# A change to a kernel

A Trainium2 kernel in raw Bass. Each change is traced through the code before it is run; then its result is given, and at the end why.

## The inputs

From the reference program:

~~~python
kernel_name = 'mk_vit_tower_cls_d1_tok_img1024_r4_9d7a92'
~~~

The reference program's inputs, by name, type and shape:

~~~text
x: float32 [64, 96, 96, 3]
cls_tok: float32 [1, 1, 256]
L0_tok_W_proj: float32 [256, 768]
L0_tok_b_proj: float32 [256]
L0_tok_pos_emb: float32 [36, 256]
L0_attn_W_qkv: float32 [256, 768]
L0_attn_b_qkv: float32 [768]
L0_attn_W_out: float32 [256, 256]
L0_attn_b_out: float32 [256]
L0_ffn_w1: float32 [1024, 256]
L0_ffn_conv_w: float32 [1024, 1, 3]
L0_ffn_conv_b: float32 [1024]
L0_ffn_w2: float32 [256, 1024]
~~~

## The kernel

This version passes the check below. Parts that the changes do not touch are left out, as marked.

~~~python
from contextlib import ExitStack
import numpy as np
import concourse.bass as bass
from concourse import mybir
F32 = mybir.dt.float32
BF16 = mybir.dt.bfloat16
ALU = mybir.AluOpType
ACT = mybir.ActivationFunctionType
AX = mybir.AxisListType
IMAGES, SIDE, CHANNELS = 64, 96, 3
PATCH = 16
GRID = SIDE // PATCH
TOKENS = GRID * GRID + 1
E = 256
HEADS = 16
DH = E // HEADS
HIDDEN = 1024
PATCH_DIM = PATCH * PATCH * CHANNELS
STRIP = PATCH * CHANNELS
LN_EPS = 1e-5
QUANT_EPS = 1e-5
QUANT_MAX = 127.0
ATTN_SCALE = E ** -0.5
ROUND = 12582912.0
P = 128
GI = 16
GROUPS = IMAGES // GI
GT = GI * TOKENS
HALF = GT // 2
HI = GI // 2
TILES = -(-GT // P)
ROWS = [min(P, GT - t * P) for t in range(TILES)]
BAND = GI * GRID
PC = PATCH_DIM // P
EC = E // P
HC = HIDDEN // P
PAIRS = GI // 2
SPAN = 64 + TOKENS
HH = HEADS // 2
TRI = 3
TK = TRI * TOKENS
NTRI = -(-HEADS // TRI)
DV = DH + 1
PITCH = TOKENS + 1
BANK = 512
XFILLS = 2 * PC
ROUND_ACT = (1, 3, 5)
QFILLS = 8
C_ID, C_ONE = 0, P
C_SUM = 2 * P
C_ALL = C_SUM + HEADS
def triple_start(j):
    return min(TRI * j, HEADS - TRI)
def slot(h):
    return h - triple_start(h // TRI)
def constants():
    c = np.zeros((P, C_ALL), np.float32)
    c[:, C_ID:C_ID + P] = np.eye(P)
    c[:, C_ONE:C_ONE + P] = 1.0
    for h in range(HEADS):
        c[slot(h) * TOKENS:(slot(h) + 1) * TOKENS, C_SUM + h] = 1.0
    return c
PER_GROUP = dict(
# ... lines 64 to 67 left out
    av_filled=PAIRS, rec=PAIRS, o_ready=PAIRS, ot_filled=PAIRS, ot_evac=PAIRS,
    op_filled=TILES, h1=TILES, stats2=TILES, mv2=TILES, var2=TILES, rstd2=TILES, xn2=TILES, am2=TILES,
    clip1=2, inv1=2, sc1=2, q1s=TILES, q1=TILES, q1t_filled=TILES, q1t_evac=TILES, dg1=TILES, rb_filled=TILES,
    rbc=1, g_filled=HC, hs=HC, acc0=HC, acc1=HC, acc2=HC, u=HC, mag=HC, amax=HC, amt_filled=1, am3=2, clip2=1, inv2=1,
    sc2=1, dg2=TILES, sb_filled=TILES, us=HC, q2=HC - len(ROUND_ACT), q2_act=len(ROUND_ACT), us_up=len(ROUND_ACT), y_filled=TILES, out_ready=TILES, out_stored=16 * TILES,
)
CREDIT = dict(out_ready=1, out_stored=1)
def build(nc, x, cls_tok, w_proj, b_proj, pos, w_qkv, b_qkv, w_out, b_out, w1, conv_w, conv_b, w2, consts, out):
    ctx = ExitStack()
    with ctx:
        def sb(name, shape, dt=F32):
            return ctx.enter_context(nc.sbuf_tensor(name, shape, dt))
        def sem(name):
            return ctx.enter_context(nc.semaphore(name))
# ... lines 82 to 92 left out
        cw = sb("cw", [P, HC, 3])
# ... lines 94 to 111 left out
        PTW = NTRI * SPAN
# ... lines 113 to 126 left out
        diag = sb("diag", [P, TILES, P])
        rbc = sb("rbc", [P, GT])
        hs = sb("hs", [P, 2, GI * PITCH + 2])
        acc = sb("acc", [P, 3, GT])
        amax = sb("amax", [P, GT])
        small3 = sb("small3", [P, 4, TILES])
        q2 = sb("q2", [P, HC, GT], BF16)
# ... lines 134 to 140 left out
        ps = ctx.enter_context(nc.psum_tensor("ps", [P, 8 * BANK], F32))
        def bank(b, n=1):
            return ps[:, b * BANK:(b + n) * BANK]
        held = sem("held")
        vscr = nc.dram_tensor("vscr", [GT, E], F32).ap()
        tscr = nc.dram_tensor("tscr", [GT, E], F32).ap()
        S = {name: sem(name) for name in PER_GROUP}
        def upto(name, g, n=None):
            k = PER_GROUP[name]
            return g * k + (k if n is None else n) + CREDIT.get(name, 0)
# ... lines 151 to 160 left out
        def pairs_of(t):
            return -(-(t * P + ROWS[t]) // (2 * TOKENS))
        def mid_order(with_front):
            order = []
            for s in range(PAIRS + 1):
                if s < PAIRS:
                    order += [("scores", s)]
                    if s < 2:
                        order += [("qk_late", 6 + s)]
                order += [("project", t) for t in range(2) if pairs_of(t) + 4 == s]
                order += [(k, s - d) for k, d in (("turn_probs", 1), ("values", 2), ("turn_out", 3)) if s - d >= 0]
                if s == 0:
                    order += [("residual", t) for t in range(TILES)]
            order += [("pixels", 0), ("pixels", 1), ("values", 7), ("project", 2), ("norm2", 0), ("turn_out", 6),
                      ("pixels", 2), ("pixels", 3), ("pixels", 4), ("norm2", 1), ("project", 3), ("pixels", 5),
                      ("pixels", 6), ("turn_out", 7), ("norm2", 2), ("pixels", 7), ("pixels", 8), ("pixels", 9),
                      ("project", 4), ("norm2", 3)]
            return order if with_front else [(k, i) for k, i in order if k not in FRONT_STEPS]
        def back_order(with_front):
            first = range(TILES - 1)
            order = [("load_silu", 0), ("scale1", 0)] + [("diag1", t) for t in first]
            order += [("pixels", 10), ("pixels", 11)] + [("row_scale1", t) for t in first]
            order += [("patch", 0)] + [("quant1", t) for t in first]
            order += [("norm2", 4), ("scale1", 1), ("diag1", 4), ("patch", 1), ("row_scale1", 4), ("quant1", 4),
                      ("rbc", 0), ("embed", 0), ("expand", 0), ("expand", 1), ("embed", 1), ("patch", 2)]
            front = {0: [("embed", 2), ("patch", 3)],
                     1: [("patch", 4), ("embed", 3), ("norm1", 0), ("turn1", 0)],
                     2: [("norm1", 1), ("norm1", 2), ("turn1", 1), ("turn1", 2), ("embed", 4)],
                     3: [("norm1", 3), ("norm1", 4), ("turn1", 3), ("turn1", 4), ("qk", 0)],
                     4: [("qk", 1), ("qk", 2)], 5: [("qk", 3), ("vals", 0)],
                     6: [("vals", 1), ("vals", 2)], 7: [("vals", 3), ("vals", 4)], 8: [("qk", 4)], 9: [("qk", 5)]}
            for c in range(HC + 2):
                if 2 <= c + 1 < HC:
                    order.append(("expand", c + 1))
                if c < HC:
                    order.append(("hidden", c))
                if 0 <= c - 1 < HC:
                    order.append(("conv", c - 1))
                if 0 <= c - 2 < HC:
                    order.append(("absmax", c - 2))
                order += front.get(c, [])
            order += [("turn_max", 0), ("scale2", 0)]
            order += [("diag2", t) for t in range(TILES)] + [("row_scale2", t) for t in range(TILES)]
            order += [("quant2", c) for c in range(HC)] + [("down", c) for c in range(HC)]
            order += [("result", t) for t in range(TILES)]
            return order if with_front else [(k, i) for k, i in order if k not in FRONT_STEPS]
        FRONT_STEPS = {"pixels", "patch", "embed", "norm1", "turn1", "qk", "vals"}
        FRONT0 = [("pixels", i) for i in range(XFILLS)] + [
            ("patch", 0), ("patch", 1), ("embed", 0), ("patch", 2), ("embed", 1), ("norm1", 0), ("turn1", 0),
            ("patch", 3), ("embed", 2), ("norm1", 1), ("turn1", 1), ("patch", 4), ("embed", 3), ("norm1", 2),
            ("turn1", 2), ("embed", 4), ("norm1", 3), ("turn1", 3), ("norm1", 4), ("turn1", 4)]\
            + [("qk", i) for i in range(4)] + [("w_sum", 0), ("w_sum", 1), ("w_scale", 0)]\
            + [("vals", t) for t in range(TILES)] + [("qk", 4), ("qk", 5), ("ternary", 0), ("ternary", 1)]\
            + [("turn_weights", 0)]
        def run(engine, steps):
            def play(order, g):
                for name, i in order:
                    if name in steps:
                        steps[name](g + 1 if name in FRONT_STEPS else g, i)
            play(FRONT0, -1)
            with engine.Fori(0, GROUPS - 1) as g:
                play(mid_order(True) + back_order(True), g)
            play(mid_order(False) + back_order(False), GROUPS - 1)
        QK = [(n, m) for m0 in (2, 0) for n in range(2) for m in (m0, m0 + 1)]
        def taps(c, k):
            return hs[:, c % 2, k:k + GI * PITCH].rearrange("p (b n) -> p b n", b=GI)[:, :, 0:TOKENS]
        def hidden_bank(c):
            return 2 * ((c + 1) % 2)
        def project_at(t):
            return bank([7, 7, 2, 3, 7][t])[:, 0:E]
        def qk_bank(i):
            return bank(4 + i % 2 if i < 4 else 4)
        def down_at(t):
            return bank([6, 7, 5][t // 2])[:, (t % 2) * E:(t % 2 + 1) * E]
        block = ctx.enter_context(nc.Block())
        @block.sync
        def _(sp):
            def load_x(g):
                for wp in range(GRID):
                    sp.dma_start(xr[:, wp, :].rearrange("p (i k) -> p i k", i=PATCH), x_v[g, wp])\
                        .then_inc(S["x_left" if wp < GRID // 2 else "x_right"], 16)
            sp.dma_start(wp_raw, w_proj.rearrange("(m p) k -> p m k", p=P)).then_inc(ld_wp, 16)
            load_x(0)
            sp.wait_ge(tab_sum, 1)
            sp.dma_start(tscr.rearrange("(b n) e -> n b e", n=TOKENS),
                         pt37[:, 0:1, :].to_broadcast([TOKENS, GI, E])).then_inc(tab_stored, 16)
            sp.wait_ge(tab_stored, 16)
            full = (TILES - 1) * P
# ... lines 249 to 280 left out
            def outputs(g):
                for t in range(TILES):
                    sp.wait_ge(S["out_ready"], upto("out_ready", g, t + 1))
                    sp.dma_start(out_v[g, t * P:t * P + ROWS[t]], h1[0:ROWS[t], t, :])\
                        .then_inc(S["out_stored"], 16)
# ... lines 286 to 298 left out
        def _(pool):
            for dst in (mv1[:, :, :], mv2[:, :, :], small2[:, :, :], small3[:, :, :]):
                pool.memset(dst, 1.0).then_inc(cleared, 1)
            pool.memset(patT[:, :, :], 0.0).then_inc(cleared, 1)
            pool.memset(small1[:, 2, :], -0.5).then_inc(cleared, 1)
            pool.memset(hs[:, :, :], 0.0).then_inc(cleared, 1)
            pool.memset(vblk[:, :, :, :], 0.0).then_inc(kb_cleared, 1)
            pool.memset(kb[:, :, :, :, :], 0.0).then_inc(kb_cleared, 1)
            pool.wait_ge(cleared, 7)
            pool.wait_ge(ld_cst, 16)
            pool.wait_ge(kb_cleared, 2)
            pool.tensor_scalar(vblk[:, :, :, DH],
                               cst[0:TK, C_SUM:C_ALL].unsqueeze(1).to_broadcast([TK, GI, HEADS]),
                               1.0, 0.0, ALU.mult, ALU.add).then_inc(vones, 1)
            def rstd1(g, t):
                pool.wait_ge(S["mv1"], upto("mv1", g, t + 1))
                pool.sem_inc(held, 1)
                pool.tensor_scalar(small1[:, 0, t:t + 1], mv1[:, t, 1:2], LN_EPS, 0.0, ALU.add, ALU.add).then_inc(S["var1"], 1)
                pool.wait_ge(S["var1"], upto("var1", g, t + 1))
                pool.tensor_tensor(small1[:, 1, t:t + 1], small1[:, 0, t:t + 1], small1[:, 2, t:t + 1], ALU.pow)\
                    .then_inc(S["rstd1"], 1)
            def residual(g, t):
                r = ROWS[t]
                pool.wait_ge(S["xn1"], upto("xn1", g, t + 1))
                pool.tensor_tensor(h0[0:r, t, :], h0[0:r, t, :], bo[0:r, :], ALU.add).then_inc(S["h0b"], 1)
            def rstd2(g, t):
                pool.wait_ge(S["mv2"], upto("mv2", g, t + 1))
                pool.sem_inc(held, 1)
                pool.tensor_scalar(small2[:, 0, t:t + 1], mv2[:, t, 1:2], LN_EPS, 0.0, ALU.add, ALU.add).then_inc(S["var2"], 1)
                pool.wait_ge(S["var2"], upto("var2", g, t + 1))
                pool.tensor_tensor(small2[:, 1, t:t + 1], small2[:, 0, t:t + 1], small1[:, 2, t:t + 1], ALU.pow)\
                    .then_inc(S["rstd2"], 1)
            pool.wait_ge(ld_small, 16 * 6)
            run(pool, dict(embed=rstd1, residual=residual, project=rstd2))
        @block.scalar
        def _(act):
            act.dma_start(cst[:, :], consts).then_inc(ld_cst, 16)
# ... lines 336 to 343 left out
            act.dma_start(bo[:, :], b_out.rearrange("(a e) -> a e", a=1).to_broadcast([P, E])).then_inc(ld_small, 16)
            act.dma_start(cw[:, :, :], conv_w.rearrange("(c p) a k -> p c (a k)", p=P)).then_inc(ld_small, 16)
            act.dma_start(cb[:, :], conv_b.rearrange("(c p) -> p c", p=P), allow_slow_non_contiguous=True).then_inc(ld_small, 32)
            for k in range(3):
# ... lines 348 to 352 left out
            def pixels(g, f):
                w, c = divmod(f, PC)
                act.wait_ge(S["xt_filled"], upto("xt_filled", g, f + 1))
                dst = patT[:, c, :].rearrange("p (b n) -> p b n", b=GI)[:, :, 1:TOKENS]\
                    .rearrange("p b (h w) -> p w b h", w=GRID)
                act.activation(dst[:, 3 * w:3 * w + 3],
                               bank(4 + f % 2)[:, 0:3 * BAND].rearrange("p (w b h) -> p w b h", w=3, b=GI),
                               ACT.Copy).then_inc(S["xt_evac"], 1)
            def turn1(g, t):
                act.wait_ge(S["xnt_filled"], upto("xnt_filled", g, t + 1))
                r = ROWS[t]
                act.activation(xlnT[:, :, t * P:t * P + r],
                               bank(4 + t % 2)[:, 0:2 * P].rearrange("p (m q) -> p m q", m=2)[:, :, 0:r], ACT.Copy)\
                    .then_inc(S["xnt_evac"], 1)
            def qk(g, i):
                n, m = QK[i]
                act.wait_ge(S["qk_filled"], upto("qk_filled", g, i + 1))
                dst = qT if m < 2 else kT
                act.activation(dst[:, m % 2, n * HALF:(n + 1) * HALF], qk_bank(i)[:, 0:HALF], ACT.Identity,
                               bias=bqk[:, m:m + 1]).then_inc(S["qk_evac"], 1)
            def scores(g, p):
                act.wait_ge(S["sub"], upto("sub", g, p + 1))
                act.activation(probs[0:SPAN, p % 3], probs[0:SPAN, p % 3], ACT.Exp).then_inc(S["probs"], 1)
            def turn_probs(g, p):
                act.wait_ge(S["pt_filled"], upto("pt_filled", g, p + 1))
                if p >= 2:
                    act.wait_ge(S["av_filled"], upto("av_filled", g, p - 1))
                act.activation(pT[0:TK, p % 2].rearrange("p (a j) q -> p a j q", a=2),
                               bank(4, 2)[0:TK].rearrange("p (a c) -> p a c", a=2)[:, :, 0:3 * SPAN]
                               .rearrange("p a (j q) -> p a j q", j=3), ACT.Copy).then_inc(S["pt_evac"], 1)
            def turn_out(g, p):
                act.wait_ge(S["ot_filled"], upto("ot_filled", g, p + 1))
                for i in range(2):
                    col = (2 * p + i) * TOKENS
                    ins = act.activation(oT[:, :, col:col + TOKENS],
                                         bank(7)[:, 0:2 * P].rearrange("p (m q) -> p m q", m=2)
                                         [:, :, 64 * i:64 * i + TOKENS], ACT.Copy)
                ins.then_inc(S["ot_evac"], 1)
# ... lines 391 to 400 left out
            def turn_quant(g, t):
                r = ROWS[t]
                act.wait_ge(S["q1t_filled"], upto("q1t_filled", g, t + 1))
                act.activation(q1T[:, :, t * P:t * P + r],
                               bank(2 + t % 2)[:, 0:P].bitcast(BF16).rearrange("p (m q) -> p m q", m=2)[:, :, 0:r],
                               ACT.Copy).then_inc(S["q1t_evac"], 1)
            def rbc_copy(g, _):
                act.wait_ge(S["rb_filled"], upto("rb_filled", g))
                act.activation(rbc[:, :], bank(0, 2)[:, 0:GT], ACT.Copy).then_inc(S["rbc"], 1)
            def hidden(g, c):
                act.wait_ge(S["hs"], upto("hs", g, c + 1))
                if c >= 3:
                    act.wait_ge(S["amax"], upto("amax", g, c - 2))
                act.activation(acc[:, c % 3].rearrange("p (b n) -> p b n", b=GI), taps(c, 1), ACT.Identity,
                               bias=cb[:, c:c + 1], scale=cw[:, c, 1:2]).then_inc(S["acc0"], 1)
            def conv(g, c):
                act.wait_ge(S["acc2"], upto("acc2", g, c + 1))
                act.activation(u[:, c], acc[:, c % 3], ACT.Silu).then_inc(S["u"], 1)
                act.wait_ge(S["u"], upto("u", g, c + 1))
                act.activation(acc[:, c % 3], u[:, c], ACT.Abs).then_inc(S["mag"], 1)
            def quant2(g, c):
                if c in ROUND_ACT:
                    n = ROUND_ACT.index(c) + 1
                    act.wait_ge(S["us"], upto("us", g, c + 1))
                    act.activation(u[:, c], u[:, c], ACT.Copy, bias=ROUND).then_inc(S["us_up"], 1)
                    act.wait_ge(S["us_up"], upto("us_up", g, n))
                    act.activation(q2[:, c], u[:, c], ACT.Copy, bias=-ROUND).then_inc(S["q2_act"], 1)
            def load_silu(g, _):
                act.activation(wstat[:, 8:9], ident[:, 0:1], ACT.Silu)
            run(act, dict(pixels=pixels, turn1=turn1, qk=qk, qk_late=qk, scores=scores, turn_probs=turn_probs,
                          turn_out=turn_out, load_silu=load_silu, quant1=quant1, rbc=rbc_copy, hidden=hidden,
                          conv=conv, quant2=quant2))
        @block.tensor
        def _(pe):
            def transpose(dst, src):
                n = src.shape[0]
                idt = ident if src.dtype == F32 else identb
                return pe.transpose(dst, src, idt[0:n, 0:n])
            pe.wait_ge(ld_cst, 16)
            pe.wait_ge(ld_wp, 16)
            for k in range(3):
# ... lines 442 to 446 left out
                ins.then_inc(wpt_filled, 1)
            def pixels(g, f):
                w, c = divmod(f, PC)
                if c == 0:
# ... lines 451 to 473 left out
            def turn1(g, t):
                r = ROWS[t]
                pe.wait_ge(S["xn1"], upto("xn1", g, t + 1))
                if t >= 2:
                    pe.wait_ge(S["xnt_evac"], upto("xnt_evac", g, t - 1))
                for m in range(EC):
                    ins = transpose(bank(4 + t % 2)[:, m * P:m * P + r], xn1[0:r, t, m * P:(m + 1) * P])
                ins.then_inc(S["xnt_filled"], 1)
            def qk(g, i):
                n, m = QK[i]
                if i == 0:
                    if isinstance(g, int) and g == 0:
                        pe.wait_ge(ld_w, 32)
                    pe.wait_ge(S["xnt_evac"], upto("xnt_evac", g))
                if i >= 2:
                    pe.wait_ge(S["qk_evac"], upto("qk_evac", g, i - 1 if i < 4 else i))
                for k in range(EC):
                    ins = pe.matmul(qk_bank(i)[:, 0:HALF], wqkv[:, k, m * P:(m + 1) * P],
                                    xlnT[:, k, n * HALF:(n + 1) * HALF], start=(k == 0), stop=(k == EC - 1))
                ins.then_inc(S["qk_filled"], 1)
            def vals(g, t):
                r = ROWS[t]
                if t == 0:
                    pe.wait_ge(S["h0_added"], upto("h0_added", g))
                if t >= 2:
                    pe.wait_ge(S["v_ready"], upto("v_ready", g, t - 1))
                for k in range(EC):
                    ins = pe.matmul(bank(6 + t % 2)[0:r, 0:E], xlnT[:, k, t * P:t * P + r], wqkv[:, k, 2 * E:3 * E],
                                    start=(k == 0), stop=(k == EC - 1))
                ins.then_inc(S["v_filled"], 1)
            def sbank(p):
                return 2 * ((p + 1) % 2)
            def scores(g, p):
                if p == 0:
                    pe.wait_ge(S["qk_evac"], upto("qk_evac", g, 6))
                    pe.wait_ge(S["kb"], upto("kb", g))
                if p == PAIRS // 2:
                    pe.wait_ge(S["qk_evac"], upto("qk_evac", g))
                if p >= 2:
                    pe.wait_ge(S["sub"], upto("sub", g, p - 1))
                for m in range(EC):
                    for i in range(2):
                        img = 2 * p + i
                        w = 64 if i == 0 else TOKENS
                        ins = pe.matmul(bank(sbank(p) + m)[64 * i:64 * i + w, 0:HALF],
                                        qT[:, m, img * TOKENS:img * TOKENS + w],
                                        kb[:, m, img].rearrange("p h k -> p (h k)"), start=True, stop=True)
                ins.then_inc(S["s_filled"], 1)
            def turn_probs(g, p):
                pe.wait_ge(S["probs"], upto("probs", g, p + 1))
                if p == 0:
                    pe.wait_ge(S["qk_evac"], upto("qk_evac", g))
                    pe.wait_ge(S["out_ready"], upto("out_ready", g, 0))
                if p >= 1:
                    pe.wait_ge(S["pt_evac"], upto("pt_evac", g, p))
                flat = probs[:, p % 3].rearrange("p h k -> p (h k)")
                for j in range(NTRI):
                    a = triple_start(j) * TOKENS
                    ins = transpose(bank(4 + j // 3)[0:TK, (j % 3) * SPAN:(j % 3 + 1) * SPAN], flat[0:SPAN, a:a + TK])
                ins.then_inc(S["pt_filled"], 1)
# ... lines 534 to 578 left out
            def row_scale(g, t, b, ready, filled):
                r = ROWS[t]
                pe.wait_ge(S[ready], upto(ready, g, t + 1))
                pe.matmul(bank(b, 2)[:, t * P:t * P + r], ones[0:r, :], diag[0:r, t, 0:r],
                          start=True, stop=True).then_inc(S[filled], 1)
            def row_scale1(g, t):
                row_scale(g, t, 0, "dg1", "rb_filled")
            def expand(g, c):
                if c == 0:
                    pe.wait_ge(S["q1t_evac"], upto("q1t_evac", g))
                if c == 1:
                    pe.wait_ge(S["rbc"], upto("rbc", g))
                if c >= 2:
                    pe.wait_ge(S["hs"], upto("hs", g, c - 1))
                for n in range(2):
                    for k in range(EC):
                        ins = pe.matmul(bank(hidden_bank(c) + n)[:, 0:HALF], t1[:, k, c * P:(c + 1) * P],
                                        q1T[:, k, n * HALF:(n + 1) * HALF], start=(k == 0), stop=(k == EC - 1))
                ins.then_inc(S["g_filled"], 1)
            def turn_max(g, _):
                pe.wait_ge(S["amax"], upto("amax", g))
                for t in range(TILES):
                    ins = transpose(bank(0, 2)[0:ROWS[t], t * P:(t + 1) * P], amax[:, t * P:t * P + ROWS[t]])
                ins.then_inc(S["amt_filled"], 1)
            def row_scale2(g, t):
                row_scale(g, t, 2, "dg2", "sb_filled")
            def down(g, c):
                if c in ROUND_ACT:
                    pe.wait_ge(S["q2_act"], upto("q2_act", g, ROUND_ACT.index(c) + 1))
                else:
                    pe.wait_ge(S["q2"], upto("q2", g, sum(k not in ROUND_ACT for k in range(c + 1))))
                for t in range(TILES):
                    r = ROWS[t]
                    ins = pe.matmul(down_at(t)[0:r], q2[:, c, t * P:t * P + r], t2[:, c, :],
                                    start=(c == 0 and t % 2 == 0), stop=(c == HC - 1), skip_group_check=True)
                    if c == HC - 1:
                        ins.then_inc(S["y_filled"], 1)
            def w_scale(g, _):
                pe.wait_ge(w_abs, 2)
                pe.matmul(bank(3)[:, 0:2], ones, wstat[:, 0:2], start=True, stop=True).then_inc(w_tot, 1)
# ... lines 619 to 638 left out
        def _(dve):
# ... lines 640 to 650 left out
            def embed(g, t):
# ... lines 652 to 661 left out
                dve.bn_aggr(mv1[0:r, t, :], st1[0:r, t, :]).then_inc(S["mv1"], 1)
            def norm1(g, t):
                r = ROWS[t]
                dve.wait_ge(S["rstd1"], upto("rstd1", g, t + 1))
                dve.tensor_scalar(xn1[0:r, t, :], h0[0:r, t, :], mv1[0:r, t, 0:1], small1[0:r, 1, t:t + 1],
                                  ALU.subtract, ALU.mult).then_inc(S["xn1"], 1)
            def vals(g, t):
                r = ROWS[t]
                if t == 0 and not (isinstance(g, int) and g == 0):
                    dve.wait_ge(S["v_stored"], upto("v_stored", g, 0))
                if t == 0:
                    dve.wait_ge(bv_scaled, 1)
                dve.wait_ge(S["v_filled"], upto("v_filled", g, t + 1))
                dve.scalar_tensor_tensor(out=v[0:r, t, :], in0=bank(6 + t % 2)[0:r, 0:E], scalar=ATTN_SCALE,
                                         in1=bv[0:r, :], op0=ALU.mult, op1=ALU.add)\
                    .then_inc(S["v_ready"], 1)
            def sview(p):
                return bank(2 * ((p + 1) % 2), 2)[0:SPAN].rearrange("p (m c) -> p m c", m=2)[:, :, 0:HALF]\
                    .rearrange("p m (h k) -> p m h k", h=HH)
            def scores(g, p):
                dve.wait_ge(S["s_filled"], upto("s_filled", g, p + 1))
                mx = mxb[0:SPAN, p % 2, :].rearrange("p (m h) -> p m h", m=2)
                dve.tensor_reduce(mx, sview(p), AX.X, ALU.max).then_inc(S["mx"], 1)
                dve.wait_ge(S["mx"], upto("mx", g, p + 1))
                if p >= 3:
                    dve.wait_ge(S["pt_filled"], upto("pt_filled", g, p - 2))
                dst = probs[0:SPAN, p % 3].rearrange("p (m h) k -> p m h k", m=2)
                dve.tensor_tensor(dst, sview(p), mx.unsqueeze(3).to_broadcast([SPAN, 2, HH, TOKENS]),
                                  ALU.subtract).then_inc(S["sub"], 1)
# ... lines 691 to 713 left out
            def norm2(g, t):
                r = ROWS[t]
                dve.wait_ge(S["rstd2"], upto("rstd2", g, t + 1))
                dve.tensor_scalar(xn2[0:r, t, :], h1[0:r, t, :], mv2[0:r, t, 0:1], small2[0:r, 1, t:t + 1],
                                  ALU.subtract, ALU.mult).then_inc(S["xn2"], 1)
                dve.wait_ge(S["xn2"], upto("xn2", g, t + 1))
                dve.tensor_reduce(small2[0:r, 2, t:t + 1], xn2[0:r, t, :], AX.X, ALU.max,
                                  apply_absolute_value=True).then_inc(S["am2"], 1)
# ... lines 722 to 731 left out
            def diagonal(t, scale, done):
                r = ROWS[t]
                dve.tensor_scalar(diag[0:r, t, 0:r], ident[0:r, 0:r], scale[0:r, t:t + 1], None, ALU.mult)\
                    .then_inc(S[done], 1)
            def diag1(g, t):
                if t in (0, TILES - 1):
                    dve.wait_ge(S["sc1"], upto("sc1", g, 1 + t // (TILES - 1)))
                diagonal(t, small2[:, 5, :], "dg1")
            def diag2(g, t):
                if t == 0:
                    dve.wait_ge(S["sc2"], upto("sc2", g))
                diagonal(t, small3[:, 2, :], "dg2")
            def quant1(g, t):
                r = ROWS[t]
                dve.wait_ge(S["q1s"], upto("q1s", g, t + 1))
                if t >= 2:
                    dve.wait_ge(S["q1t_filled"], upto("q1t_filled", g, t - 1))
                dve.tensor_scalar(q1[0:r, t % 2, :], xn2[0:r, t, :], ROUND, None, ALU.subtract)\
                    .then_inc(S["q1"], 1)
            def hidden(g, c):
                if c == 0:
                    dve.wait_ge(S["rbc"], upto("rbc", g))
                dve.wait_ge(S["g_filled"], upto("g_filled", g, c + 1))
                if c >= 2:
                    dve.wait_ge(S["acc2"], upto("acc2", g, c - 1))
                src = bank(hidden_bank(c), 2).rearrange("p (n c) -> p n c", n=2)[:, :, 0:HALF]\
                    .rearrange("p n (b k) -> p n b k", b=HI)
                dst = taps(c, 1).rearrange("p (n b) k -> p n b k", n=2)
                dve.tensor_tensor(dst, src, rbc[:, :].rearrange("p (n b k) -> p n b k", n=2, b=HI), ALU.mult)\
                    .then_inc(S["hs"], 1)
            def conv(g, c):
                a = acc[:, c % 3].rearrange("p (b n) -> p b n", b=GI)
                dve.wait_ge(S["acc0"], upto("acc0", g, c + 1))
                dve.scalar_tensor_tensor(out=a, in0=taps(c, 0), scalar=cw[:, c, 0:1], in1=a,
                                         op0=ALU.mult, op1=ALU.add).then_inc(S["acc1"], 1)
                dve.wait_ge(S["acc1"], upto("acc1", g, c + 1))
                dve.scalar_tensor_tensor(out=a, in0=taps(c, 2), scalar=cw[:, c, 2:3], in1=a,
                                         op0=ALU.mult, op1=ALU.add).then_inc(S["acc2"], 1)
            def absmax(g, c):
                dve.wait_ge(S["mag"], upto("mag", g, c + 1))
                if c >= 1:
                    dve.wait_ge(S["amax"], upto("amax", g, c))
                dve.tensor_tensor(amax[:, :], acc[:, c % 3], amax[:, :] if c else acc[:, c % 3], ALU.max)\
                    .then_inc(S["amax"], 1)
            def scale2(g, _):
                last = TILES - 1
                dve.wait_ge(S["amt_filled"], upto("amt_filled", g))
                dve.tensor_reduce(small3[:, 0, 0:last], bank(0).rearrange("p (t q) -> p t q", t=last), AX.X,
                                  ALU.max).then_inc(S["am3"], 1)
                dve.tensor_reduce(small3[0:ROWS[last], 0, last:TILES], bank(1)[0:ROWS[last], 0:P], AX.X,
                                  ALU.max).then_inc(S["am3"], 1)
                dve.wait_ge(S["am3"], upto("am3", g))
                dve.tensor_scalar(small3[:, 1, :], small3[:, 0, :], QUANT_EPS, None, ALU.max)\
                    .then_inc(S["clip2"], 1)
                dve.wait_ge(S["clip2"], upto("clip2", g))
                dve.reciprocal(small3[:, 2, :], small3[:, 1, :]).then_inc(S["inv2"], 1)
                dve.tensor_scalar(small3[:, 3, :], small3[:, 1, :], 1.0 / QUANT_MAX, wstat[:, 5:6],
                                  ALU.mult, ALU.mult)
                dve.wait_ge(S["inv2"], upto("inv2", g))
                dve.tensor_scalar(small3[:, 2, :], small3[:, 2, :], QUANT_MAX, None, ALU.mult)\
                    .then_inc(S["sc2"], 1)
            def quant2(g, c):
                if c == 0:
                    dve.wait_ge(S["sb_filled"], upto("sb_filled", g))
                dve.tensor_tensor(u[:, c], u[:, c], bank(2, 2)[:, 0:GT], ALU.mult).then_inc(S["us"], 1)
                if c >= 1 and c - 1 not in ROUND_ACT:
                    round2(g, c - 1)
                if c == HC - 1:
                    round2(g, c)
            def round2(g, c):
                dve.wait_ge(S["us"], upto("us", g, c + 1))
                dve.tensor_scalar(q2[:, c], u[:, c], ROUND, ROUND, ALU.add, ALU.subtract).then_inc(S["q2"], 1)
            def result(g, t):
                r = ROWS[t]
                if t % 2 == 0:
                    dve.wait_ge(S["y_filled"], upto("y_filled", g, min(t + 2, TILES)))
                dve.scalar_tensor_tensor(out=h1[0:r, t, :], in0=down_at(t)[0:r], scalar=small3[0:r, 3, t:t + 1],
                                         in1=h1[0:r, t, :], op0=ALU.mult, op1=ALU.add).then_inc(S["out_ready"], 1)
            def w_sum(g, k):
                dve.wait_ge((ld_w1, ld_w2)[k], 16)
                dve.tensor_reduce(wstat[:, k:k + 1], (w1_raw, w2_raw)[k], AX.X, ALU.add,
                                  apply_absolute_value=True).then_inc(w_abs, 1)
            def w_scale(g, _):
                dve.wait_ge(w_tot, 1)
                dve.tensor_scalar(wstat[:, 4:6], bank(3)[:, 0:2], 1.0 / (HIDDEN * E), QUANT_EPS,
                                  ALU.mult, ALU.max).then_inc(w_mean, 1)
                dve.wait_ge(w_mean, 1)
                dve.reciprocal(wstat[:, 6:8], wstat[:, 4:6]).then_inc(w_inv, 1)
            def ternary(g, k):
                raw, done = ((w1_raw, tern1), (w2_raw, tern2))[k]
                step = (w1_step, w2_step)[k]
                dve.wait_ge(w_inv, 1)
                dve.tensor_scalar(raw, raw, wstat[:, 6 + k:7 + k], ROUND, ALU.mult, ALU.add).then_inc(step, 1)
                dve.wait_ge(step, 1)
                dve.tensor_scalar(raw, raw, ROUND, 1.0, ALU.subtract, ALU.min).then_inc(step, 1)
                dve.wait_ge(step, 2)
                dve.wait_ge(wpt_filled, 3)
                dve.tensor_scalar(done, raw, -1.0, None, ALU.max).then_inc(tern, 1)
            def turn_weights(g, _):
                for m in range(EC):
# ... lines 832 to 834 left out
                    dve.wait_ge(ternT_filled, 3 + half)
                    dve.tensor_copy(t2[:, 4 * half:4 * half + 4, :].rearrange("p c e -> p (c e)"),
                                    bank([3, 0][half]).bitcast(BF16)).then_inc(ternT_ready, 1)
            run(dve, dict(embed=embed, norm1=norm1, vals=vals, scores=scores, values=values, project=project,
                          norm2=norm2, scale1=scale1, diag1=diag1, quant1=quant1, hidden=hidden, conv=conv,
                          absmax=absmax, scale2=scale2, diag2=diag2, quant2=quant2, result=result,
                          w_sum=w_sum, w_scale=w_scale, ternary=ternary, turn_weights=turn_weights))
_INS = ['x', 'cls_tok', 'L0_tok_W_proj', 'L0_tok_b_proj', 'L0_tok_pos_emb', 'L0_attn_W_qkv', 'L0_attn_b_qkv',
        'L0_attn_W_out', 'L0_attn_b_out', 'L0_ffn_w1', 'L0_ffn_conv_w', 'L0_ffn_conv_b', 'L0_ffn_w2']
def kernel(**inputs):
# ... lines 845 to 849 left out
    for name, a in given:
        arrays[f"in_{name}_dram"] = a
        args.append(nc.dram_tensor(f"in_{name}_dram", a.shape, mybir.dt.from_np(a.dtype), kind="ExternalInput").ap())
    args.append(nc.dram_tensor("out_0_dram", (IMAGES, TOKENS, E), F32, kind="ExternalOutput").ap())
# ... lines 854 to 857 left out
~~~

## The check

Each version is built for the chip and then run in the instruction-level simulator with its race detector on. The run must end, and the outputs must be finite and agree with the reference within bounds. A version can fail by a data race, a semaphore race, a deadlock, NaN or inf, wrong values, a read of memory that it has not written, or a refusal by the build. The simulator fills memory that was never written with NaN and refuses most reads of bytes that still belong to an earlier tile.

## Change 1, to the kernel above

~~~diff
--- before.py
+++ after.py
@@ -44,7 +44,8 @@
 PITCH = TOKENS + 1
 BANK = 512
 XFILLS = 2 * PC
-ROUND_ACT = (1, 3, 5)
+SIDE_POOL = (0, 2, 4, 6)
+RING = 4
 QFILLS = 8
 C_ID, C_ONE = 0, P
 C_SUM = 2 * P
@@ -68,8 +69,8 @@
     av_filled=PAIRS, rec=PAIRS, o_ready=PAIRS, ot_filled=PAIRS, ot_evac=PAIRS,
     op_filled=TILES, h1=TILES, stats2=TILES, mv2=TILES, var2=TILES, rstd2=TILES, xn2=TILES, am2=TILES,
     clip1=2, inv1=2, sc1=2, q1s=TILES, q1=TILES, q1t_filled=TILES, q1t_evac=TILES, dg1=TILES, rb_filled=TILES,
-    rbc=1, g_filled=HC, hs=HC, acc0=HC, acc1=HC, acc2=HC, u=HC, mag=HC, amax=HC, amt_filled=1, am3=2, clip2=1, inv2=1,
-    sc2=1, dg2=TILES, sb_filled=TILES, us=HC, q2=HC - len(ROUND_ACT), q2_act=len(ROUND_ACT), us_up=len(ROUND_ACT), y_filled=TILES, out_ready=TILES, out_stored=16 * TILES,
+    rbc=1, g_filled=HC, hs=HC, acc0=HC, acc1=HC, side=len(SIDE_POOL), acc2_pool=len(SIDE_POOL), acc2=HC - len(SIDE_POOL), u=HC, mag=HC, amax=HC, amt_filled=1, am3=2, clip2=1, inv2=1,
+    sc2=1, dg2=TILES, sb_filled=TILES, us=HC, q2=HC, y_filled=TILES, out_ready=TILES, out_stored=16 * TILES,
 )
 CREDIT = dict(out_ready=1, out_stored=1)
 def build(nc, x, cls_tok, w_proj, b_proj, pos, w_qkv, b_qkv, w_out, b_out, w1, conv_w, conv_b, w2, consts, out):
@@ -127,7 +128,7 @@
         diag = sb("diag", [P, TILES, P])
         rbc = sb("rbc", [P, GT])
         hs = sb("hs", [P, 2, GI * PITCH + 2])
-        acc = sb("acc", [P, 3, GT])
+        acc = sb("acc", [P, RING, GT])
         amax = sb("amax", [P, GT])
         small3 = sb("small3", [P, 4, TILES])
         q2 = sb("q2", [P, HC, GT], BF16)
@@ -164,53 +165,58 @@
             order = []
             for s in range(PAIRS + 1):
                 if s < PAIRS:
-                    order += [("scores", s)]
-                    if s < 2:
-                        order += [("qk_late", 6 + s)]
+                    order.append(("scores", s))
+                if s == 0:
+                    order += [("qk_late", 6), ("qk_late", 7)]
                 order += [("project", t) for t in range(2) if pairs_of(t) + 4 == s]
-                order += [(k, s - d) for k, d in (("turn_probs", 1), ("values", 2), ("turn_out", 3)) if s - d >= 0]
+                if s >= 1:
+                    order.append(("turn_probs", s - 1))
+                if s < PAIRS:
+                    order.append(("exp", s))
+                order += [(k, s - d) for k, d in (("values", 2), ("turn_out", 3)) if s - d >= 0]
                 if s == 0:
                     order += [("residual", t) for t in range(TILES)]
             order += [("pixels", 0), ("pixels", 1), ("values", 7), ("project", 2), ("norm2", 0), ("turn_out", 6),
                       ("pixels", 2), ("pixels", 3), ("pixels", 4), ("norm2", 1), ("project", 3), ("pixels", 5),
                       ("pixels", 6), ("turn_out", 7), ("norm2", 2), ("pixels", 7), ("pixels", 8), ("pixels", 9),
-                      ("project", 4), ("norm2", 3)]
+                      ("norm2", 3), ("project", 4), ("pixels", 10), ("pixels", 11)]
             return order if with_front else [(k, i) for k, i in order if k not in FRONT_STEPS]
         def back_order(with_front):
             first = range(TILES - 1)
-            order = [("load_silu", 0), ("scale1", 0)] + [("diag1", t) for t in first]
-            order += [("pixels", 10), ("pixels", 11)] + [("row_scale1", t) for t in first]
-            order += [("patch", 0)] + [("quant1", t) for t in first]
-            order += [("norm2", 4), ("scale1", 1), ("diag1", 4), ("patch", 1), ("row_scale1", 4), ("quant1", 4),
-                      ("rbc", 0), ("embed", 0), ("expand", 0), ("expand", 1), ("embed", 1), ("patch", 2)]
-            front = {0: [("embed", 2), ("patch", 3)],
-                     1: [("patch", 4), ("embed", 3), ("norm1", 0), ("turn1", 0)],
-                     2: [("norm1", 1), ("norm1", 2), ("turn1", 1), ("turn1", 2), ("embed", 4)],
-                     3: [("norm1", 3), ("norm1", 4), ("turn1", 3), ("turn1", 4), ("qk", 0)],
-                     4: [("qk", 1), ("qk", 2)], 5: [("qk", 3), ("vals", 0)],
-                     6: [("vals", 1), ("vals", 2)], 7: [("vals", 3), ("vals", 4)], 8: [("qk", 4)], 9: [("qk", 5)]}
-            for c in range(HC + 2):
+            order = [("load_silu", 0), ("patch", 0), ("scale1", 0)] + [("diag1", t) for t in first]
+            order += [("row_scale1", t) for t in first]
+            order += [("quant1", 0), ("quant1", 1), ("norm2", 4), ("scale1", 1), ("diag1", 4), ("quant1", 2),
+                      ("quant1", 3), ("row_scale1", 4), ("quant1", 4), ("rbc", 0), ("embed", 0), ("expand", 0),
+                      ("expand", 1), ("patch", 1)]
+            front = {0: [("norm1", 0), ("turn1", 0), ("embed", 1), ("patch", 2)],
+                     1: [("norm1", 1), ("turn1", 1), ("embed", 2), ("patch", 3)],
+                     2: [("norm1", 2), ("turn1", 2), ("embed", 3), ("patch", 4)],
+                     3: [("norm1", 3), ("turn1", 3), ("embed", 4), ("qk", 0)],
+                     4: [("norm1", 4), ("turn1", 4), ("qk", 1)],
+                     5: [("qk", 2), ("qk", 3)],
+                     6: [("vals", 0), ("vals", 1)],
+                     7: [("keep_vals", 0), ("keep_vals", 1), ("vals", 2), ("vals", 3)],
+                     8: [("keep_vals", 2), ("keep_vals", 3), ("vals", 4), ("qk", 4)],
+                     9: [("keep_vals", 4), ("qk", 5)]}
+            for c in range(HC + 3):
                 if 2 <= c + 1 < HC:
                     order.append(("expand", c + 1))
                 if c < HC:
                     order.append(("hidden", c))
-                if 0 <= c - 1 < HC:
-                    order.append(("conv", c - 1))
-                if 0 <= c - 2 < HC:
-                    order.append(("absmax", c - 2))
                 order += front.get(c, [])
+                order += [(k, c - d) for k, d in (("conv", 1), ("silu", 2), ("absmax", 3)) if 0 <= c - d < HC]
             order += [("turn_max", 0), ("scale2", 0)]
             order += [("diag2", t) for t in range(TILES)] + [("row_scale2", t) for t in range(TILES)]
             order += [("quant2", c) for c in range(HC)] + [("down", c) for c in range(HC)]
             order += [("result", t) for t in range(TILES)]
             return order if with_front else [(k, i) for k, i in order if k not in FRONT_STEPS]
-        FRONT_STEPS = {"pixels", "patch", "embed", "norm1", "turn1", "qk", "vals"}
+        FRONT_STEPS = {"pixels", "patch", "embed", "norm1", "turn1", "qk", "vals", "keep_vals"}
         FRONT0 = [("pixels", i) for i in range(XFILLS)] + [
             ("patch", 0), ("patch", 1), ("embed", 0), ("patch", 2), ("embed", 1), ("norm1", 0), ("turn1", 0),
             ("patch", 3), ("embed", 2), ("norm1", 1), ("turn1", 1), ("patch", 4), ("embed", 3), ("norm1", 2),
             ("turn1", 2), ("embed", 4), ("norm1", 3), ("turn1", 3), ("norm1", 4), ("turn1", 4)]\
             + [("qk", i) for i in range(4)] + [("w_sum", 0), ("w_sum", 1), ("w_scale", 0)]\
-            + [("vals", t) for t in range(TILES)] + [("qk", 4), ("qk", 5), ("ternary", 0), ("ternary", 1)]\
+            + [(k, t) for t in range(TILES) for k in ("vals", "keep_vals")] + [("qk", 4), ("qk", 5), ("ternary", 0), ("ternary", 1)]\
             + [("turn_weights", 0)]
         def run(engine, steps):
             def play(order, g):
@@ -224,12 +230,17 @@
         QK = [(n, m) for m0 in (2, 0) for n in range(2) for m in (m0, m0 + 1)]
         def taps(c, k):
             return hs[:, c % 2, k:k + GI * PITCH].rearrange("p (b n) -> p b n", b=GI)[:, :, 0:TOKENS]
+        def wait_conv(engine, g, c):
+            if c in SIDE_POOL:
+                engine.wait_ge(S["acc2_pool"], upto("acc2_pool", g, SIDE_POOL.index(c) + 1))
+            else:
+                engine.wait_ge(S["acc2"], upto("acc2", g, sum(k not in SIDE_POOL for k in range(c + 1))))
         def hidden_bank(c):
             return 2 * ((c + 1) % 2)
         def project_at(t):
             return bank([7, 7, 2, 3, 7][t])[:, 0:E]
         def qk_bank(i):
-            return bank(4 + i % 2 if i < 4 else 4)
+            return bank(5 if i in (1, 3, 7) else 4)
         def down_at(t):
             return bank([6, 7, 5][t // 2])[:, (t % 2) * E:(t % 2 + 1) * E]
         block = ctx.enter_context(nc.Block())
@@ -328,8 +339,22 @@
                 pool.wait_ge(S["var2"], upto("var2", g, t + 1))
                 pool.tensor_tensor(small2[:, 1, t:t + 1], small2[:, 0, t:t + 1], small1[:, 2, t:t + 1], ALU.pow)\
                     .then_inc(S["rstd2"], 1)
+            def conv(g, c):
+                if c in SIDE_POOL:
+                    n = SIDE_POOL.index(c) + 1
+                    a = acc[:, c % RING].rearrange("p (b n) -> p b n", b=GI)
+                    pool.wait_ge(S["acc1"], upto("acc1", g, c + 1))
+                    pool.sem_inc(held, 1)
+                    pool.tensor_scalar(taps(c, 2), taps(c, 2), cw[:, c, 2:3], 1.0, ALU.mult, ALU.mult)\
+                        .then_inc(S["side"], 1)
+                    pool.wait_ge(S["side"], upto("side", g, n))
+                    pool.tensor_tensor(a, taps(c, 2), a, ALU.add).then_inc(S["acc2_pool"], 1)
+            def quant2(g, c):
+                pool.wait_ge(S["us"], upto("us", g, c + 1))
+                pool.sem_inc(held, 1)
+                pool.tensor_scalar(q2[:, c], u[:, c], ROUND, -ROUND, ALU.add, ALU.add).then_inc(S["q2"], 1)
             pool.wait_ge(ld_small, 16 * 6)
-            run(pool, dict(embed=rstd1, residual=residual, project=rstd2))
+            run(pool, dict(conv=conv, quant2=quant2, embed=rstd1, residual=residual, project=rstd2))
         @block.scalar
         def _(act):
             act.dma_start(cst[:, :], consts).then_inc(ld_cst, 16)
@@ -370,7 +395,7 @@
                 dst = qT if m < 2 else kT
                 act.activation(dst[:, m % 2, n * HALF:(n + 1) * HALF], qk_bank(i)[:, 0:HALF], ACT.Identity,
                                bias=bqk[:, m:m + 1]).then_inc(S["qk_evac"], 1)
-            def scores(g, p):
+            def exp(g, p):
                 act.wait_ge(S["sub"], upto("sub", g, p + 1))
                 act.activation(probs[0:SPAN, p % 3], probs[0:SPAN, p % 3], ACT.Exp).then_inc(S["probs"], 1)
             def turn_probs(g, p):
@@ -409,27 +434,20 @@
                 act.activation(rbc[:, :], bank(0, 2)[:, 0:GT], ACT.Copy).then_inc(S["rbc"], 1)
             def hidden(g, c):
                 act.wait_ge(S["hs"], upto("hs", g, c + 1))
-                if c >= 3:
-                    act.wait_ge(S["amax"], upto("amax", g, c - 2))
-                act.activation(acc[:, c % 3].rearrange("p (b n) -> p b n", b=GI), taps(c, 1), ACT.Identity,
+                if c >= RING:
+                    act.wait_ge(S["amax"], upto("amax", g, c - RING + 1))
+                act.activation(acc[:, c % RING].rearrange("p (b n) -> p b n", b=GI), taps(c, 1), ACT.Identity,
                                bias=cb[:, c:c + 1], scale=cw[:, c, 1:2]).then_inc(S["acc0"], 1)
-            def conv(g, c):
-                act.wait_ge(S["acc2"], upto("acc2", g, c + 1))
-                act.activation(u[:, c], acc[:, c % 3], ACT.Silu).then_inc(S["u"], 1)
+            def silu(g, c):
+                wait_conv(act, g, c)
+                act.activation(u[:, c], acc[:, c % RING], ACT.Silu).then_inc(S["u"], 1)
                 act.wait_ge(S["u"], upto("u", g, c + 1))
-                act.activation(acc[:, c % 3], u[:, c], ACT.Abs).then_inc(S["mag"], 1)
-            def quant2(g, c):
-                if c in ROUND_ACT:
-                    n = ROUND_ACT.index(c) + 1
-                    act.wait_ge(S["us"], upto("us", g, c + 1))
-                    act.activation(u[:, c], u[:, c], ACT.Copy, bias=ROUND).then_inc(S["us_up"], 1)
-                    act.wait_ge(S["us_up"], upto("us_up", g, n))
-                    act.activation(q2[:, c], u[:, c], ACT.Copy, bias=-ROUND).then_inc(S["q2_act"], 1)
+                act.activation(acc[:, c % RING], u[:, c], ACT.Abs).then_inc(S["mag"], 1)
             def load_silu(g, _):
                 act.activation(wstat[:, 8:9], ident[:, 0:1], ACT.Silu)
-            run(act, dict(pixels=pixels, turn1=turn1, qk=qk, qk_late=qk, scores=scores, turn_probs=turn_probs,
+            run(act, dict(pixels=pixels, turn1=turn1, qk=qk, qk_late=qk, exp=exp, turn_probs=turn_probs,
                           turn_out=turn_out, load_silu=load_silu, quant1=quant1, rbc=rbc_copy, hidden=hidden,
-                          conv=conv, quant2=quant2))
+                          silu=silu))
         @block.tensor
         def _(pe):
             def transpose(dst, src):
@@ -484,9 +502,13 @@
                 if i == 0:
                     if isinstance(g, int) and g == 0:
                         pe.wait_ge(ld_w, 32)
+                    pe.wait_ge(S["xnt_evac"], upto("xnt_evac", g, -(-HALF // P)))
+                if i == 2:
                     pe.wait_ge(S["xnt_evac"], upto("xnt_evac", g))
                 if i >= 2:
-                    pe.wait_ge(S["qk_evac"], upto("qk_evac", g, i - 1 if i < 4 else i))
+                    pe.wait_ge(S["qk_evac"], upto("qk_evac", g, {5: 5, 6: 6}.get(i, i - 1)))
+                if i == 7:
+                    pe.wait_ge(S["out_ready"], upto("out_ready", g, 0))
                 for k in range(EC):
                     ins = pe.matmul(qk_bank(i)[:, 0:HALF], wqkv[:, k, m * P:(m + 1) * P],
                                     xlnT[:, k, n * HALF:(n + 1) * HALF], start=(k == 0), stop=(k == EC - 1))
@@ -603,10 +625,7 @@
             def row_scale2(g, t):
                 row_scale(g, t, 2, "dg2", "sb_filled")
             def down(g, c):
-                if c in ROUND_ACT:
-                    pe.wait_ge(S["q2_act"], upto("q2_act", g, ROUND_ACT.index(c) + 1))
-                else:
-                    pe.wait_ge(S["q2"], upto("q2", g, sum(k not in ROUND_ACT for k in range(c + 1))))
+                pe.wait_ge(S["q2"], upto("q2", g, c + 1))
                 for t in range(TILES):
                     r = ROWS[t]
                     ins = pe.matmul(down_at(t)[0:r], q2[:, c, t * P:t * P + r], t2[:, c, :],
@@ -665,7 +684,7 @@
                 dve.wait_ge(S["rstd1"], upto("rstd1", g, t + 1))
                 dve.tensor_scalar(xn1[0:r, t, :], h0[0:r, t, :], mv1[0:r, t, 0:1], small1[0:r, 1, t:t + 1],
                                   ALU.subtract, ALU.mult).then_inc(S["xn1"], 1)
-            def vals(g, t):
+            def keep_vals(g, t):
                 r = ROWS[t]
                 if t == 0 and not (isinstance(g, int) and g == 0):
                     dve.wait_ge(S["v_stored"], upto("v_stored", g, 0))
@@ -753,25 +772,26 @@
                     dve.wait_ge(S["rbc"], upto("rbc", g))
                 dve.wait_ge(S["g_filled"], upto("g_filled", g, c + 1))
                 if c >= 2:
-                    dve.wait_ge(S["acc2"], upto("acc2", g, c - 1))
+                    wait_conv(dve, g, c - 2)
                 src = bank(hidden_bank(c), 2).rearrange("p (n c) -> p n c", n=2)[:, :, 0:HALF]\
                     .rearrange("p n (b k) -> p n b k", b=HI)
                 dst = taps(c, 1).rearrange("p (n b) k -> p n b k", n=2)
                 dve.tensor_tensor(dst, src, rbc[:, :].rearrange("p (n b k) -> p n b k", n=2, b=HI), ALU.mult)\
                     .then_inc(S["hs"], 1)
             def conv(g, c):
-                a = acc[:, c % 3].rearrange("p (b n) -> p b n", b=GI)
+                a = acc[:, c % RING].rearrange("p (b n) -> p b n", b=GI)
                 dve.wait_ge(S["acc0"], upto("acc0", g, c + 1))
                 dve.scalar_tensor_tensor(out=a, in0=taps(c, 0), scalar=cw[:, c, 0:1], in1=a,
                                          op0=ALU.mult, op1=ALU.add).then_inc(S["acc1"], 1)
-                dve.wait_ge(S["acc1"], upto("acc1", g, c + 1))
-                dve.scalar_tensor_tensor(out=a, in0=taps(c, 2), scalar=cw[:, c, 2:3], in1=a,
-                                         op0=ALU.mult, op1=ALU.add).then_inc(S["acc2"], 1)
+                if c not in SIDE_POOL:
+                    dve.wait_ge(S["acc1"], upto("acc1", g, c + 1))
+                    dve.scalar_tensor_tensor(out=a, in0=taps(c, 2), scalar=cw[:, c, 2:3], in1=a,
+                                             op0=ALU.mult, op1=ALU.add).then_inc(S["acc2"], 1)
             def absmax(g, c):
                 dve.wait_ge(S["mag"], upto("mag", g, c + 1))
                 if c >= 1:
                     dve.wait_ge(S["amax"], upto("amax", g, c))
-                dve.tensor_tensor(amax[:, :], acc[:, c % 3], amax[:, :] if c else acc[:, c % 3], ALU.max)\
+                dve.tensor_tensor(amax[:, :], acc[:, c % RING], amax[:, :] if c else acc[:, c % RING], ALU.max)\
                     .then_inc(S["amax"], 1)
             def scale2(g, _):
                 last = TILES - 1
@@ -794,13 +814,6 @@
                 if c == 0:
                     dve.wait_ge(S["sb_filled"], upto("sb_filled", g))
                 dve.tensor_tensor(u[:, c], u[:, c], bank(2, 2)[:, 0:GT], ALU.mult).then_inc(S["us"], 1)
-                if c >= 1 and c - 1 not in ROUND_ACT:
-                    round2(g, c - 1)
-                if c == HC - 1:
-                    round2(g, c)
-            def round2(g, c):
-                dve.wait_ge(S["us"], upto("us", g, c + 1))
-                dve.tensor_scalar(q2[:, c], u[:, c], ROUND, ROUND, ALU.add, ALU.subtract).then_inc(S["q2"], 1)
             def result(g, t):
                 r = ROWS[t]
                 if t % 2 == 0:
@@ -835,7 +848,7 @@
                     dve.wait_ge(ternT_filled, 3 + half)
                     dve.tensor_copy(t2[:, 4 * half:4 * half + 4, :].rearrange("p c e -> p (c e)"),
                                     bank([3, 0][half]).bitcast(BF16)).then_inc(ternT_ready, 1)
-            run(dve, dict(embed=embed, norm1=norm1, vals=vals, scores=scores, values=values, project=project,
+            run(dve, dict(embed=embed, norm1=norm1, keep_vals=keep_vals, scores=scores, values=values, project=project,
                           norm2=norm2, scale1=scale1, diag1=diag1, quant1=quant1, hidden=hidden, conv=conv,
                           absmax=absmax, scale2=scale2, diag2=diag2, quant2=quant2, result=result,
                           w_sum=w_sum, w_scale=w_scale, ternary=ternary, turn_weights=turn_weights))
~~~

### Trace

1. Hunks in order.
 - Constants: `ROUND_ACT` goes; `SIDE_POOL = (0, 2, 4, 6)` and `RING = 4` come.
 - `PER_GROUP`: adds `side=4`, `acc2_pool=4`; `acc2` becomes 4; `q2` becomes 8; `q2_act` and `us_up` go.
 - `acc` grows from 3 to 4 slots of GT = 592 fp32.
 - Orders: `exp`, `silu` and `keep_vals` become separate steps; `qk` is interleaved with `turn1`; pixels 10 and 11 move earlier.
 - `wait_conv` is new; `qk_bank` gives bank 5 for i in (1, 3, 7), else bank 4.
 - GpSimd gains `conv` (in-place scale of `hs`, add into `acc`) and `quant2` (writes `q2`).
 - ScalarE: `scores` becomes `exp`, `conv` becomes `silu`, and `hidden` indexes by `RING`.
 - TensorE `qk`: the `xnt_evac`, `qk_evac` and `out_ready` waits change; `down` waits on `q2` alone.
 - VectorE: `vals` becomes `keep_vals`; `hidden`, `conv`, `absmax` and `quant2` are adapted.

2. Counts. `SIDE_POOL` has 4 entries, so `acc2_pool` and `side` rise 4 per group and `acc2` 4. `wait_conv(c=4)` asks `acc2_pool` for 3, `wait_conv(c=5)` asks `acc2` for 3 (c = 1, 3, 5). These agree with the increments. Two semaphore names come and two go. `acc` grows by 592*4 = 2368 bytes per partition; the total cannot be formed because the allocations are partly left out.

3. GpSimd `conv`. Does the in-place scaling of `taps(c, 2)` destroy a tap still to be read? `taps(c, 1)` is read by ScalarE before `acc0`, and VectorE reads `taps(c, 0)` after waiting for `acc0` and before incrementing `acc1`. GpSimd waits `acc1` at c+1, so both reads are over. With TOKENS = 37 and PITCH = 38, `taps(c, 2)` covers columns 2+38b to 38+38b, the last being the zero pad; zero times a finite weight stays zero. The add reads the scaled bytes after `pool.wait_ge(S["side"], ...)`, which is the wait the Trainium skill asks for between dependent instructions. All operands are in SBUF, legal for GpSimd.

4. Who loads `cw` before GpSimd reads it? `pool.wait_ge(ld_small, 16 * 6)` precedes `run`. The printed loads give 16 for `bo`, 16 for `cw`, 32 for `cb`; the remaining loads are in left-out lines, so nothing is charged here.

5. Slot reuse of `hs` and `acc`. VectorE `hidden(2)` calls `wait_conv(dve, g, 0)`, which is `acc2_pool` 1. ScalarE `hidden(4)` waits `amax` 1, i.e. `absmax(0)`, for slot 0; `hidden(7)` waits 4, i.e. `absmax(3)`, for slot 3. Both are placed earlier in the common order, so no cycle appears: `absmax(c-4)` stands at iteration c-1, and `conv(c-2)` also at iteration c-1.

6. GpSimd `quant2`. It waits `us` at c+1, reads `u`, writes `q2`. TensorE `down(c)` waits `q2` at c+1. The old group's reads of `q2` end before `y_filled`, which VectorE `result` awaits before the next group's `us`. The reads of `u` end before `q2` is incremented, and the chain `down`, `y_filled`, `result` orders them before the next `silu`. The constants `ROUND, -ROUND` with add, add give the former rounding.

7. TensorE `qk`, input side. QK order is (n0,m2), (n0,m3), (n1,m2), (n1,m3), (n0,m0), (n0,m1), (n1,m0), (n1,m1). For n = 0 the moving operand needs columns 0 to 295 of `xlnT`. HALF = 296, so `-(-HALF // P)` = 3, and tiles 0 to 2 cover 384 columns. i = 2 reads columns 296 to 591 and waits for all 5. The reads of `xlnT` are covered.

8. TensorE `qk`, output side. Does the weaker wait still free the PSUM bank? `turn1(t)` writes `bank(4 + t % 2)`: tiles 0, 2, 4 use bank 4, tiles 1, 3 use bank 5. Follow `FRONT0`, which ends its first run with `("turn1", 3), ("norm1", 4), ("turn1", 4)` and then `("qk", 0)`.
 - `turn1(4)` waits `xn1` 5 and `xnt_evac` t-1 = 3, transposes into bank 4 columns 0 to 255, and raises `xnt_filled` to 5.
 - `qk(0)` follows on the same queue. It waits `ld_w`, then `xnt_evac` 3, already met. `i >= 2` is false. Its matmul writes `qk_bank(0)` = bank 4, columns 0 to 295.
 - ScalarE `turn1(4)` reads `bank(4)[:, 0:2 * P]` only after `xnt_filled` 5, and raises `xnt_evac` to 5 after that read.
 Nothing makes `qk(0)` wait for `xnt_evac` 5. The old line `pe.wait_ge(S["xnt_evac"], upto("xnt_evac", g))` at i = 0 did; it now stands under `if i == 2`. So TensorE overwrites bank 4 while ScalarE reads the transposed tile 4. The overlap is of the same bytes.

9. Could another wait close it? The only TensorE steps between are none: `norm1` belongs to VectorE. The `xn1` wait comes before the transpose, so it says nothing about its evacuation. Program order on TensorE orders its two writes only. The Trainium skill's PSUM page states that a TensorE write and a ScalarE read of one bank and quadrant at once are a collision and that the hardware does not arbitrate.

10. `qk(1)` in `FRONT0` writes bank 5, last held by `turn1(3)`, whose evacuation is `xnt_evac` 4. The known count is still only 3, so that access is unordered too.

11. The loop order. `front[3]` ends with `("qk", 0)`; `front[4]` has `("turn1", 4), ("qk", 1)`. `qk(0)` fills bank 4, then `turn1(4)` waits only `xnt_evac` 3 and writes bank 4 again. ScalarE `qk(0)` reads bank 4 under `qk_filled` 1, and its `qk_evac` 1 is not awaited by `turn1(4)`. `qk(1)` likewise lacks a wait for tile 3 in bank 5. The loop repeats the fault with the roles swapped.

12. Remaining places. `qk(2)` waits `qk_evac` 1 for bank 4; `qk(3)` waits 2 for bank 5; `qk(5)` waits 5 and `qk(6)` waits 6 for bank 4, both correct. `qk(7)` waits 6 for the earlier bank 5 use and `out_ready` for `down_at(4)` in bank 5. `keep_vals(t)` is put before `vals(t+2)` in both orders, so the `v_ready` wait has its producer earlier. `exp` sits after `turn_probs(s-1)`, which needs `probs` of s-1, produced at the previous iteration.

13. Forecast. The arithmetic, the ring and the GpSimd steps hold. The first fault met is in the prologue, ahead of the loop: `qk(0)` into bank 4 against ScalarE's read of `turn1(4)`, with no ordering on any schedule. A data race in PSUM should be reported before any value is compared.

Verdict before the run: it fails with a data race (chance of passing: 4 in 100).

### Result

The version failed with a data race.

~~~text
PsumBankConflict: PSUM bank conflict (core 0): PE WRITE(ps) and the earlier Activation READ(ps) both use PSUM bank 5, partitions 0-31, and nothing orders them: the earlier instruction is Activation instruction #28 and engine PE is only synchronized with Activation instructions through #27.
Prior Instruction I-576 : ACT Activation wait:S[xnt_filled]>=4 out=[dt.float32@xlnT_set+384:[[1184, 128], [592, 2], [1, 128]]] in=[dt.float32@ps_set+2560:[[4096, 128], [1, 256]], 0, 1, 0] func=ActivationFunctionType.Copy  update:S[xnt_evac]++1
Current Instruction I-1141 :  PE Matmult out=[dt.float32@ps_set+2560:[[4096, 128], [1, 296]]] in=[dt.float32@xlnT_set:[[1184, 128], [1, 296]], dt.float32@wqkv_set+384:[[1536, 128], [1, 128]]] start_tensor_calc=True stop_tensor_calc=False tile_size=(128, 128) tile_position=(0, 0) 
~~~

## Trying a fix

Step 10 found this fault: `qk(1)`, weights at offset 384, writes bank 5 knowing Activation through #27, while `turn1(3)`, #28 with `xnt_filled` 4, reads it. Steps 8 and 11 give the bank 4 cases. Each needs its evacuation wait, with one order in prologue and loop.

~~~diff
--- before.py
+++ after.py
@@ -215,6 +215,6 @@
             ("patch", 0), ("patch", 1), ("embed", 0), ("patch", 2), ("embed", 1), ("norm1", 0), ("turn1", 0),
             ("patch", 3), ("embed", 2), ("norm1", 1), ("turn1", 1), ("patch", 4), ("embed", 3), ("norm1", 2),
-            ("turn1", 2), ("embed", 4), ("norm1", 3), ("turn1", 3), ("norm1", 4), ("turn1", 4)]\
-            + [("qk", i) for i in range(4)] + [("w_sum", 0), ("w_sum", 1), ("w_scale", 0)]\
+            ("turn1", 2), ("embed", 4), ("norm1", 3), ("turn1", 3), ("qk", 0), ("norm1", 4), ("turn1", 4)]\
+            + [("qk", i) for i in range(1, 4)] + [("w_sum", 0), ("w_sum", 1), ("w_scale", 0)]\
             + [(k, t) for t in range(TILES) for k in ("vals", "keep_vals")] + [("qk", 4), ("qk", 5), ("ternary", 0), ("ternary", 1)]\
             + [("turn_weights", 0)]
@@ -495,4 +495,6 @@
                 if t >= 2:
                     pe.wait_ge(S["xnt_evac"], upto("xnt_evac", g, t - 1))
+                if t == TILES - 1:
+                    pe.wait_ge(S["qk_evac"], upto("qk_evac", g, 1))
                 for m in range(EC):
                     ins = transpose(bank(4 + t % 2)[:, m * P:m * P + r], xn1[0:r, t, m * P:(m + 1) * P])
@@ -504,4 +506,6 @@
                         pe.wait_ge(ld_w, 32)
                     pe.wait_ge(S["xnt_evac"], upto("xnt_evac", g, -(-HALF // P)))
+                if i == 1:
+                    pe.wait_ge(S["xnt_evac"], upto("xnt_evac", g, TILES - 1))
                 if i == 2:
                     pe.wait_ge(S["xnt_evac"], upto("xnt_evac", g))
~~~

Both orders now run `turn1(3)`, `qk(0)`, `turn1(4)`, `qk(1)`. `qk(0)` follows evacuation 3 of bank 4, `turn1(4)` follows `qk_evac` 1, and `qk(1)` follows evacuation 4 of bank 5. ScalarE plays the same order, so each new wait has an earlier producer and no cycle appears. No buffer or count grows. The remaining risk is a second fault in the moved `patch` and `quant1` steps, whose lines are partly left out. Chance of passing: 84 in 100.

The patched version passed the check.

The pass confirms that the three hunks together leave no reported conflict in banks 4 and 5; it proves none of them alone, and the patched version was not run on a chip. The patch cures the fault with real waits and keeps the interleaved order. It gives up the overlap of `turn1(4)` with the evacuation of `qk(0)`, and of `qk(1)` with tile 3's, which the shared banks forbid.

## Why change 1 failed

The deciding rule, from the Trainium skill's PSUM page: a TensorE write and a ScalarE read in one bank and quadrant together raise `PSUM_COLLISION` with mostly wrong data. The passing kernel put these fills in the same banks, but `qk(0)` waited for the full `xnt_evac` first. A run on a chip would go wrong whenever the write overlaps the read in time, and also when it comes before the read, since it covers columns that the read still needs.

The trace in hindsight. The forecast of a PSUM data race was right, and step 10 holds the message's pair. Step 13 is false in "The first fault met is ... `qk(0)` into bank 4": the fault reported first was `qk(1)` in bank 5, likely because `turn1(4)`'s read had not been recorded when `qk(0)` was checked. Step 8 is false in "transposes into bank 4 columns 0 to 255": tile 4 has 592 − 512 = 80 rows, so columns 0 to 79 and 128 to 207; the overlap with `qk(0)` stands. The failing run stopped in the prologue, so step 11's loop fault was not shown by it; the patched version closes it with the `qk_evac` wait in `turn1` and the wait for `TILES - 1` evacuations at `i == 1`. Step 4 rested on left-out lines.

To carry over. When a full wait is weakened so that the first consumer can start early, check it both for the data read and for every buffer or PSUM bank it was freeing, in the prologue order and the loop order separately.
